# A change to a kernel

A Trainium2 kernel in raw Bass for eight cores. Each change is traced through the code before it is run; then its result is given, and at the end why.

## The inputs

From the reference program:

~~~python
kernel_name = 'mk_decoder_preln_d1_seqx_r8_67efe1'
~~~

The reference program's inputs, by name, type and shape, before any split over the cores:

~~~text
x: float32 [8, 256, 128]
ctx_1024: float32 [8, 256, 128]
mask_SxS2_ff0: float32 [256, 256]
L0_attn_qk_w: float32 [128, 256]
L0_attn_qk_b: float32 [256]
L0_attn_v_w: float32 [128, 128]
L0_attn_cproj_w: float32 [128, 128]
L0_attn_resid_gain: float32 [1, 16, 1, 1]
L0_attn_skip_gain: float32 [1, 16, 1, 1]
L0_attn_centre_gain: float32 [1, 16, 1, 1]
L0_xattn_qkv_base_w: float32 [384, 384]
L0_xattn_qkv_spline_w: float32 [384, 384, 8]
L0_xattn_qkv_scaler: float32 [384, 384]
L0_xattn_out_base_w: float32 [128, 128]
L0_xattn_out_spline_w: float32 [128, 128, 8]
L0_xattn_out_scaler: float32 [128, 128]
L0_ffn_w_gate: int32 [384, 128]
L0_ffn_w_up: int32 [384, 128]
L0_ffn_w_down: int32 [128, 384]
~~~

## The kernel

This version passes the check below. Parts that the changes do not touch are left out, as marked.

~~~python
from contextlib import ExitStack
import numpy as np
import concourse.bass as bass
from concourse import mybir
from concourse.alu_op_type import AluOpType as ALU
ACT = mybir.ActivationFunctionType
F32 = mybir.dt.float32
F32R = mybir.dt.float32r
BF16 = mybir.dt.bfloat16
I32 = mybir.dt.int32
AX = mybir.AxisListType
CORES, S, D, H = 8, 256, 128, 16
P = 128
NT = S // P
HD = D // H
HL = 4
HG = H // HL
ROWS = P // HL
NB = 8
KP = NB + 1
FT = 3
LEAST = -3.0e38
NEG = -1.0e30
EPS = 1e-5
H_GRID = 0.4
SCALE = 1.0 / float(np.sqrt(HD))
RSQRT_MAGIC = float(0x5F3759DF)
CUBIC = 3.0 / 8.0
RSQRT_SCALE = -0.5 * CUBIC**3
PLANE_ORDER = [k + n for k in range(NB // 2) for n in (0, NB // 2)]
STEPS = PLANE_ORDER[:NB // 2] + [NB] + PLANE_ORDER[NB // 2:]
def constants():
# ... lines 33 to 44 left out
    def packed(m):
        halves = (np.ascontiguousarray(m, dtype=np.float32).view(np.uint32) >> 16).astype(np.uint16)
        return halves.view(np.float32)
# ... lines 48 to 54 left out
    def by_tile(a):
        a = np.tile(np.repeat(a, 2, axis=1).T, (H, 1)).reshape(P, NT, 1, P)
        return np.concatenate([a * SCALE, a], axis=2)
# ... lines 58 to 63 left out
COL, COLS, MASKS, ROPE, UNIFORM = constants()
NCOL = COLS.shape[1]
class Event:
    def __init__(self, sem, per=1, unit=1):
        self.sem, self.per, self.unit = sem, per, unit
    def at(self, t, n=None):
        return (t * self.per + (self.per if n is None else n)) * self.unit
def build(nc, a, out):
    with ExitStack() as ctx:
        def sb(name, shape, dt=F32):
            return ctx.enter_context(nc.sbuf_tensor(name, shape, dt))
        def sem(name):
            return ctx.enter_context(nc.semaphore(name))
        def event(name, per=1, unit=1):
            return Event(sem(name), per, unit)
        def await_(eng, ev, t, n=None):
            eng.wait_ge(ev.sem, ev.at(t, n))
        banks = [ctx.enter_context(nc.psum_tensor(f"bank{n}", [P, 512], F32)) for n in range(8)]
# ... lines 82 to 84 left out
        def col(name):
            c = S + P + COL[name]
            return first[:, c:c + 1]
# ... lines 88 to 108 left out
        def kan_w(n, c):
            return spl[:, n, c] if c < NB else base[:, n]
# ... lines 111 to 124 left out
        def warm_up(pe, n, bank, start=True):
            for _ in range(n):
                nc.tensor.matmul(bank[:], idle_in[:, 0:P], idle_in[:], start=start, stop=True, skip_group_check=True)
        class Norm:
            def __init__(self, name, bank_of):
                self.bank_of = bank_of
                self.v = [sb(f"{name}_v{t}", [P, 15]) for t in range(NT)]
                self.xn = [sb(f"{name}_xn{t}", [P, D]) for t in range(NT)]
                self.xt = sb(f"{name}_xt", [P, NT, P])
                self.step = [sem(f"{name}_step{t}") for t in range(NT)]
                self.normed = event(name + "_normed")
                self.turned = event(name + "_turned")
                self.out = event(name + "_out")
            def dve(self, dve, tiles):
                def parts(t):
                    v = self.v[t]
                    return [v[:, 0:6], v[:, 6:8], v[:, 6:7], v[:, 7:8]] + [v[:, n:n + 1] for n in range(8, 15)]
# ... lines 142 to 180 left out
            def pe(self, pe, t):
                await_(pe, self.normed, t)
                nc.tensor.transpose(self.bank_of[t][:, 0:P], self.xn[t][:], ident).then_inc(self.turned.sem, 1)
            def act(self, act, t):
                await_(act, self.turned, t)
                nc.scalar.activation(self.xt[:, t], self.bank_of[t][:, 0:P], ACT.Copy, scale=RSQRT_SCALE).then_inc(self.out.sem, 1)
# ... lines 187 to 219 left out
            def heads_upto(self, u):
                return sum(len(ls) for _, _, ls, _ in self.units[:u])
            def score_bank(self, u):
                return self.score_banks[u % len(self.score_banks)]
            def turn_bank(self, u):
                return self.turn_banks[u % len(self.turn_banks)]
            def keys_of(self, t, g):
                return keys[self.quads.index((t, g)) % len(keys)]
            def pe_products(self, units, begin):
                most = max(len(self.units[u][2]) for u in units)
                for n in range(most):
                    for u in units:
                        t, g, ls, nk = self.units[u]
                        o = self.score_bank(u)[:].rearrange("p (n k) -> p n k", n=len(ls))
                        rows = slice(g * ROWS, (g + 1) * ROWS)
                        last = nc.tensor.matmul(o[:, n, :], self.q[rows, ls[n], t, :], self.k[rows, 0:nk, :].rearrange("p t k -> p (t k)"),
                                                start=(begin and n == 0), stop=True, skip_group_check=True)
                        if n == len(ls) - 1:
                            last.then_inc(self.s_ready.sem, 1)
            def pe_scores_free(self, pe, units):
                t, g, ls, nk = self.units[units[-1]]
                before = units[-1] - len(self.score_banks)
                if before >= 0:
                    pe.wait_ge(self.e_done, self.heads_upto(before + 1))
                await_(pe, self.q_ready, t, ls[-1] + 1)
                await_(pe, self.k_ready, nk - 1)
            def act_exp(self, act, u):
                t, g, ls, nk = self.units[u]
                width = nk * P
                if u >= len(probs):
                    await_(act, self.t_ready, u - len(probs))
                for n, l in enumerate(ls):
                    h = g * HL + l
                    self.act_wait_max(act, u, n)
                    at = slice(n * width, (n + 1) * width)
                    nc.scalar.activation(probs[u % len(probs)][:, at], self.score_bank(u)[:, at], ACT.Exp,
                                         bias=self.row_max[t][:, h:h + 1], scale=self.sign).then_inc(self.e_done, 1)
            def pe_turn(self, pe, u):
                t, g, ls, nk = self.units[u]
                before = u - len(self.turn_banks)
                if before >= 0:
                    self.wait_out(pe, before)
                o = self.turn_bank(u)
                for n in range(len(ls)):
                    pe.wait_ge(self.e_done, self.heads_upto(u) + n + 1)
                    for kt in range(nk):
                        c = (kt * len(ls) + n) * P
                        last = nc.tensor.transpose(o[:, c:c + P], probs[u % len(probs)][:, (n * nk + kt) * P:(n * nk + kt + 1) * P], ident)
                last.then_inc(self.t_ready.sem, 1)
            def out_parts(self, u):
                t, g, ls, nk = self.units[u]
                dst = self.keys_of(t, g)[:, 0:nk, ls[0]:ls[0] + len(ls), :].rearrange("p t l q -> p t (l q)")
                return dst, self.turn_bank(u)[:].rearrange("p (t c) -> p t c", t=nk)
            def wait_keys_free(self, eng, u):
                n = self.quads.index(self.units[u][0:2])
                if n >= len(keys):
                    eng.wait_ge(self.pv.sem, n - len(keys) + 1)
            def dve_out(self, dve, u):
                dst, src = self.out_parts(u)
                self.wait_keys_free(dve, u)
                await_(dve, self.t_ready, u)
                nc.vector.tensor_copy(dst, src).then_inc(self.out_by_dve, 1)
            def act_out(self, act, u):
                dst, src = self.out_parts(u)
                self.wait_keys_free(act, u)
                await_(act, self.t_ready, u)
                nc.scalar.activation(dst, src, ACT.Copy).then_inc(self.out_by_act, 1)
            def wait_out(self, pe, u):
                by_act = len([n for n in self.act_outs if n <= u])
                if u in self.act_outs:
                    pe.wait_ge(self.out_by_act, by_act)
                else:
                    pe.wait_ge(self.out_by_dve, u + 1 - by_act)
# ... lines 293 to 309 left out
            def act_values(self, act, t, half):
                groups = slice(half * 2, half * 2 + 2)
                await_(act, self.pv, t, half * 2 + 2)
                nc.scalar.activation(o_group[t][:, groups].rearrange("p g q -> p (g q)"), self.values_bank[:, half * 2 * P:(half + 1) * 2 * P],
                                     ACT.Copy).then_inc(self.pv_out.sem, 1)
            def pe_turn_out(self, pe, t):
                for half in range(2):
                    await_(pe, self.pv_out, t, half + 1)
                    for g in range(half * 2, half * 2 + 2):
                        last = nc.tensor.transpose(self.out_banks[t][:, g * P:(g + 1) * P], o_group[t][:, g, :], ident)
                last.then_inc(self.o_turned.sem, 1)
            def dve_divide(self, dve, t):
                await_(dve, self.o_turned, t)
                o = self.out_banks[t][:].rearrange("p (h r) -> p h r", h=H)
                nc.vector.reciprocal(rsum[t][:], o[:, :, HD]).then_inc(self.o_rsum.sem, 1)
                await_(dve, self.o_rsum, t)
                nc.vector.tensor_tensor(o_tok[t][:].rearrange("p (h d) -> p h d", h=H), o[:, :, 0:HD],
                                        rsum[t][:].unsqueeze(2).broadcast_to([P, H, HD]), ALU.mult).then_inc(self.o_norm.sem, 1)
            def pe_flip(self, pe, t):
                bank, c = self.flip_places[t]
                await_(pe, self.o_norm, t)
                nc.tensor.transpose(bank[:, c:c + P], o_tok[t][:], ident).then_inc(self.flipped.sem, 1)
            def act_flip_out(self, act, t):
                bank, c = self.flip_places[t]
                await_(act, self.flipped, t)
                nc.scalar.activation(self.o_feat[:, t], bank[:, c:c + P], ACT.Copy).then_inc(self.flipped_out.sem, 1)
        class SelfAttention(Attention):
            def pe_scores(self, pe, *units):
                self.pe_scores_free(pe, units)
                pe.wait_ge(ld["masks"], 16)
                for u in units:
                    t, g, ls, nk = self.units[u]
                    o = self.score_bank(u)[:].rearrange("p (n k) -> p n k", n=len(ls))[:, :, (nk - 1) * P:]
                    nc.tensor.matmul(o, ident_b, causal_b.unsqueeze(1).broadcast_to([P, len(ls), P]),
                                     start=True, stop=False, skip_group_check=True)
                self.pe_products(units, False)
            def dve_max(self, dve, u):
                t, g, ls, nk = self.units[u]
                h = g * HL + ls[0]
                await_(dve, self.s_ready, u)
                nc.vector.tensor_reduce(self.row_max[t][:, h:h + len(ls)], self.score_bank(u)[:].rearrange("p (n k) -> p n k", n=len(ls)),
                                        AX.X, ALU.max, negate=True).then_inc(self.s_max, 1)
            def act_wait_max(self, act, u, n):
                act.wait_ge(self.s_max, u + 1)
        class CrossAttention(Attention):
            def pe_scores(self, pe, *units):
                self.pe_scores_free(pe, units)
                self.pe_products(units, True)
            def dve_max(self, dve, u):
                t, g, ls, nk = self.units[u]
                await_(dve, self.s_ready, u)
                o = self.score_bank(u)[:].rearrange("p (n k) -> p n k", n=len(ls))
                for n, l in enumerate(ls):
                    h = g * HL + l
                    nc.vector.tensor_tensor_reduce(o[:, n, :], o[:, n, :], mask_q[:, t], -1.0, -LEAST, ALU.add, ALU.min,
                                                   self.row_max[t][:, h:h + 1]).then_inc(self.s_max, 1)
            def act_wait_max(self, act, u, n):
                act.wait_ge(self.s_max, self.heads_upto(u + 1))
        class Splines:
            def __init__(self, name, source, ready, groups, squares, temps=None, planes=None):
                self.source, self.ready_in = source, ready
                self.groups, self.per = groups, 4 // groups
                self.squares = squares
                self.u, self.far, self.near = temps or [[sb(f"{name}_{n}{t}", [P, 4, P]) for t in range(NT)] for n in ("u", "far", "near")]
                self.planes = planes or [sb(f"{name}_planes{t}", [P, KP, P]) for t in range(NT)]
                self.folded = event(name + "_folded", groups)
                self.distance = event(name + "_distance", groups)
                self.clipped = event(name + "_clipped", 2 * groups)
                self.squared = event(name + "_squared", 2)
                self.cubed = event(name + "_cubed", 4)
                self.basis = event(name + "_basis", 2)
                self.tanh_out = event(name + "_tanh_out")
                self.silu = event(name + "_silu")
                self.masked = event(name + "_masked", NB)
                self.order = STEPS
            def at(self, n):
                return slice(n * self.per, (n + 1) * self.per)
            def act_tanh(self, act, t):
                act.wait_ge(*self.ready_in(t))
                nc.scalar.activation(self.planes[t][:, NB], self.source(t), ACT.Tanh, scale=0.5).then_inc(self.tanh_out.sem, 1)
            def act_fold(self, act, t, n):
                act.wait_ge(*self.ready_in(t))
                for k in range(4)[self.at(n)]:
                    last = nc.scalar.activation(self.u[t][:, k], self.source(t), ACT.Abs, bias=col(f"fold{k}"), scale=1.0 / H_GRID)
                last.then_inc(self.folded.sem, 1)
            def act_distance(self, act, t, n):
                u = self.u[t][:, self.at(n)]
                await_(act, self.folded, t, n + 1)
                nc.scalar.activation(u, u, ACT.Abs, bias=col("minus2")).then_inc(self.distance.sem, 1)
            def act_clip(self, act, t, n):
                u = self.u[t][:, self.at(n)]
                await_(act, self.distance, t, n + 1)
                for buf, reach in ((self.far, "plus2"), (self.near, "plus1")):
                    nc.scalar.activation(buf[t][:, self.at(n)], u, ACT.Relu, bias=col(reach), scale=-1.0).then_inc(self.clipped.sem, 1)
            def part(self, i):
                return slice(2 * i, 2 * i + 2)
            def act_square(self, act, t, i):
                await_(act, self.clipped, t, 2 * (i * self.groups // 2 + 1))
                for buf, square in zip((self.far, self.near), self.squares(t, i)):
                    last = nc.scalar.activation(square, buf[t][:, self.part(i)], ACT.Square)
                last.then_inc(self.squared.sem, 1)
            def dve_silu(self, dve, t):
                await_(dve, self.tanh_out, t)
                nc.vector.scalar_tensor_tensor(out=self.planes[t][:, NB], in0=self.planes[t][:, NB], scalar=1.0, in1=self.source(t),
                                               op0=ALU.add, op1=ALU.mult).then_inc(self.silu.sem, 1)
            def dve_cubes(self, dve, t, i):
                far, near = self.far[t][:, self.part(i)], self.near[t][:, self.part(i)]
                far2, near2 = self.squares(t, i)
                await_(dve, self.squared, t, i + 1)
                nc.vector.scalar_tensor_tensor(out=far, in0=far2, scalar=1.0 / 6.0, in1=far, op0=ALU.mult, op1=ALU.mult).then_inc(self.cubed.sem, 1)
                nc.vector.scalar_tensor_tensor(out=near2, in0=near2, scalar=4.0 / 6.0, in1=near, op0=ALU.mult, op1=ALU.mult).then_inc(self.cubed.sem, 1)
            def dve_basis(self, dve, t, i):
                far = self.far[t][:, self.part(i)]
                basis, cube = self.squares(t, i)
                await_(dve, self.cubed, t, 2 * i + 2)
                nc.vector.tensor_tensor(basis, far, cube, ALU.subtract).then_inc(self.basis.sem, 1)
            def dve_planes(self, dve, t, i):
                basis, _ = self.squares(t, i)
                await_(dve, self.basis, t, i + 1)
                for n, k in enumerate(range(4)[self.part(i)]):
                    for plane, side in ((k, ALU.is_lt), (k + 4, ALU.is_ge)):
                        nc.vector.scalar_tensor_tensor(out=self.planes[t][:, plane], in0=self.source(t), scalar=H_GRID * (k - 1.5),
                                                       in1=basis[:, n], op0=side, op1=ALU.mult).then_inc(self.masked.sem, 1)
            def pe_wait(self, pe, t, n):
                if self.order[n] == NB:
                    await_(pe, self.silu, t)
                else:
                    await_(pe, self.masked, t, n + 1 - (n > self.order.index(NB)))
        x2_added = event("x2_added")
        norm1 = Norm("norm1", [banks[6], banks[7]])
        norm2 = Norm("norm2", [banks[6], banks[4]])
        norm3 = Norm("norm3", [banks[5], banks[6]])
        all_lanes, lane_pairs = tuple(range(HL)), [(0, 1), (2, 3)]
        def by_lanes(t):
            return [(t, g, ls, NT) for ls in lane_pairs for g in range(HG)]
        self_att = SelfAttention("self", [(0, g, all_lanes, 1) for g in range(HG)] + by_lanes(1),
                                 1.0, [*banks[0:3], banks[6]], banks[3:5], banks[5], [banks[5], banks[3]], [(banks[5], 0), (banks[5], 0)],
                                 (6, 10), (x2_added.sem, 1))
        cross = CrossAttention("cross", by_lanes(0) + by_lanes(1),
                               -1.0, [banks[5], banks[0], *banks[6:8]], banks[3:5], banks[1], [banks[2], banks[0]],
                               [(banks[2], 0), (banks[0], 0)], (2, 3, 6, 7, 10, 11, 14), None)
        cross.values_free = (cross.pv_out.sem, 2)
        def beside(*parts):
            halves = [bank[:].rearrange("p (n k q) -> p n k q", n=2, k=2) for bank in parts]
            return lambda t, i: (halves[i][:, 0], halves[i][:, 1])
        def in_planes(planes):
            return lambda t, i: (planes[t][:, 2 * i:2 * i + 2], planes[t][:, 4 + 2 * i:6 + 2 * i])
        ctx_kan = Splines("ctx_kan", lambda t: ctx_t[:, t * P:(t + 1) * P], lambda t: (ld["ctx"], 16), 1, beside(banks[7], banks[7]))
        x_kan = Splines("x_kan", lambda t: norm2.xt[:, t], lambda t: (norm2.out.sem, t + 1), 2, beside(banks[6], banks[7]))
        out_kan = Splines("out_kan", lambda t: cross.o_feat[:, t], lambda t: (cross.flipped_out.sem, t + 1), 2, in_planes(x_kan.planes),
                          temps=(ctx_kan.u, ctx_kan.far, ctx_kan.near), planes=ctx_kan.planes)
        v_centre = sb("v_centre", [P, NT, D])
        extra_t = sb("extra_t", [P, NT, P])
        q_projected = event("q_projected")
        k_projected = event("k_projected")
        v_done = sem("v_done")
        centre_out = sem("centre_out")
        extra = event("extra")
        extra_out = event("extra_out")
        self_proj = event("self_proj")
        q_bank, k_bank = [banks[3], banks[5]], [banks[4], banks[2]]
        v_bank = banks[7][:].rearrange("p (t n d) -> p t n d", t=NT, n=2)
        extra_bank = banks[5]
        proj_place = [banks[5][:, P:2 * P]] * NT
        qk_sin = sb("qk_sin", [P, NT, 2 * P])
        qk_cos = sb("qk_cos", [P, NT, 2 * P])
        q_roped = sb("q_roped", [P, NT, P])
        kan_done = event("kan_done")
        sin_done = event("sin_done", 2)
        cos_done = event("cos_done", 2)
        rotated = event("rotated", 2)
        roped = event("roped")
        kan_bank = [banks[0], banks[1]]
        rot_bank = [[banks[7], banks[6]], [banks[4], banks[3]]]
        kan_v = [banks[2][:, t * P:(t + 1) * P] for t in range(NT)]
        kan_v_done = event("kan_v_done")
        out_done = event("out_done")
        x3_added = event("x3_added")
        out_place = [banks[2][:, P:2 * P], banks[3][:, 0:P]]
        h = [spl[:, 2, t].rearrange("p (f q) -> p f q", f=FT) for t in range(NT)]
        silu_table = sb("silu_table", [P, 1])
        gate_done = event("gate_done")
        up_done = event("up_done")
        silu_done = event("silu_done")
        h_done = event("h_done")
        down_done = event("down_done")
        y_added = event("y_added")
        stored = event("stored", 1, 16)
        gate_bank, up_bank, down_bank = [banks[4], banks[2]], [banks[1], banks[0]], [banks[7], banks[3]]
        with nc.Block() as block:
            @block.sync
            def _(sp):
                def load_splines(r, k):
                    sp.dma_start(spl[:, r, k::4], a["spline"][:, r, k::4]).then_inc(ld_spl[r][k], 16)
                sp.dma_start(first[:], a["first"]).then_inc(ld["first"], 16)
                sp.dma_start(qk_w[:], a["qk_w"]).then_inc(ld["qk_w"], 16)
                sp.dma_start(ctx_t[:], a["ctx_t"]).then_inc(ld["ctx"], 16)
                sp.dma_start(masks[:], a["masks"]).then_inc(ld["masks"], 16)
                sp.dma_start(scaler[:, 1:3], a["scaler"][:, 1:3]).then_inc(ld["scaler"], 16)
                load_splines(1, 0)
                load_splines(2, 0)
                sp.dma_start(attn_w[:], a["attn_w"]).then_inc(ld["attn"], 16)
                load_splines(1, 1)
                sp.dma_start(uniform[:].rearrange("p t q -> p (t q)"), a["uniform"]).then_inc(ld["uniform"], 16)
                load_splines(2, 1)
                for k in (2, 3):
                    for part in (1, 2):
                        load_splines(part, k)
                sp.dma_start(base[:], a["base"]).then_inc(ld["base"], 16)
                sp.dma_start(scaler[:, 0], a["scaler"][:, 0]).then_inc(ld["scaler_x"], 16)
                for k in range(4):
                    load_splines(0, k)
                sp.dma_start(rope_c[:], a["rope"]).then_inc(ld["rope"], 16)
                sp.dma_start(mask_q[:].rearrange("p t k -> p (t k)"), a["mask_q"]).then_inc(ld["mask_q"], 16)
                sp.dma_start(out_w[:].rearrange("p c o -> p (c o)"), a["out_w"]).then_inc(ld["out"], 16)
                sp.dma_start(ffn_i[:].rearrange("p n f -> p (n f)"), a["ffn"]).then_inc(ld["ffn"], 16)
                for t in range(NT):
                    await_(sp, y_added, t)
                    sp.dma_start(out[t], x[:, t]).then_inc(stored.sem, 16)
                await_(sp, stored, NT - 1)
            @block.gpsimd
            def _(pool):
                for att in (self_att, cross):
                    nc.gpsimd.memset(att.v_aug[:], 0.0).then_inc(ones_set, 1)
                pool.wait_ge(ones_set, 2)
                for att in (self_att, cross):
                    nc.gpsimd.memset(att.v_aug[:, :, :, HD:HD + 1], 1.0).then_inc(ones_set, 1)
                def scale(r, c, dst, done):
                    pool.wait_ge(ld_spl[r][c % 4], 16)
                    nc.gpsimd.tensor_tensor(dst, spl[:, r, c], scaler[:, r], ALU.mult).then_inc(done, 1)
                pool.wait_ge(ld["scaler"], 16)
                for i, c in enumerate(PLANE_ORDER):
                    scale(1, c, kan_w(1, c), ctx_scaled)
                    scale(2, c, spl[:, 2, c], ctx_v_scaled)
                    pool.wait_ge(ctx_scaled, i + 1)
                    pool.wait_ge(ctx_v_scaled, i + 1)
                    nc.gpsimd.tensor_tensor(kan_w(1, c), kan_w(1, c), spl[:, 2, c], ALU.add).then_inc(kan_w_ready[1], 1)
                    if i == 3:
                        pool.wait_ge(ld["base"], 16)
                        nc.gpsimd.tensor_tensor(base[:, 1], base[:, 1], base[:, 2], ALU.add).then_inc(base_summed, 1)
                        pool.wait_ge(base_summed, 1)
                        nc.gpsimd.tensor_scalar(kan_w(1, NB), base[:, 1], 0.5, None, ALU.mult).then_inc(kan_w_ready[1], 1)
                pool.wait_ge(ld["scaler_x"], 16)
                for c in STEPS:
                    if c == NB:
                        nc.gpsimd.tensor_scalar(kan_w(0, NB), base[:, 0], 0.5, None, ALU.mult).then_inc(kan_w_ready[0], 1)
                    else:
                        scale(0, c, kan_w(0, c), kan_w_ready[0])
                pool.wait_ge(ld["out"], 16)
                nc.gpsimd.tensor_scalar(kan_wo[:, NB], out_w[:, NB], 0.5, None, ALU.mult).then_inc(out_w_ready, 1)
                for c in range(2):
                    nc.gpsimd.tensor_tensor(kan_wo[:, c], out_w[:, c], out_w[:, KP], ALU.mult).then_inc(out_w_ready, 1)
                await_(pool, roped, NT - 1)
                pool.wait_ge(cross.q_ready.sem, HL)
                for l in range(HL):
                    nc.gpsimd.tensor_scalar(cross.q[:, l, 1], q_roped[:, 1], col(f"lane{l}"), None, ALU.mult).then_inc(cross.q_ready.sem, 1)
                for c in range(2, NB):
                    nc.gpsimd.tensor_tensor(kan_wo[:, c], out_w[:, c], out_w[:, KP], ALU.mult).then_inc(out_w_ready, 1)
            @block.scalar
            def _(act):
                def k_out():
                    await_(act, k_projected, NT - 1)
                    await_(act, self_att.k_ready, 0)
                    nc.scalar.activation(self_att.k[:, 1], k_bank[1][:, 0:P], ACT.Identity, bias=bias_k).then_inc(self_att.k_ready.sem, 1)
                def values_out():
                    act.wait_ge(ones_set, 4)
                    act.wait_ge(v_done, 1)
                    nc.scalar.activation(self_att.v_aug[:, :, :, 0:HD], v_bank[:, :, 0].rearrange("p t (h d) -> p t h d", d=HD),
                                         ACT.Copy).then_inc(self_att.v_ready.sem, NT)
                def extra_to_sbuf():
                    await_(act, extra, 0)
                    nc.scalar.activation(extra_t[:].rearrange("p t q -> p (t q)"), extra_bank[:, 0:NT * P], ACT.Copy).then_inc(extra_out.sem, 1)
                def q_copies(t):
                    await_(act, roped, t)
                    for l in range(HL):
                        nc.scalar.activation(cross.q[:, l, t], q_roped[:, t], ACT.Copy, scale=col(f"lane{l}")).then_inc(cross.q_ready.sem, 1)
                def v_to_sbuf():
                    await_(act, kan_v_done, NT - 1)
                    for t in range(NT):
                        nc.scalar.activation(cross.v_aug[:, t, :, 0:HD], kan_v[t].rearrange("p (h d) -> p h d", d=HD),
                                             ACT.Copy).then_inc(cross.v_ready.sem, 1)
                def bring_silu():
                    nc.scalar.activation(silu_table[:], col("minus2"), ACT.Silu)
                def gate(t):
                    await_(act, gate_done, t)
                    nc.scalar.activation(h[t].rearrange("p f q -> p (f q)"), gate_bank[t][:, 0:FT * P], ACT.Silu).then_inc(silu_done.sem, 1)
                act.wait_ge(ld["first"], 16)
                ctx_kan.act_fold(act, 0, 0)
                ctx_kan.act_distance(act, 0, 0)
                for t in range(NT):
                    norm1.act(act, t)
                ctx_kan.act_clip(act, 0, 0)
                k_out()
                ctx_kan.act_fold(act, 1, 0)
                self_att.act_exp(act, 0)
                values_out()
                for u in range(1, 4):
                    self_att.act_exp(act, u)
                extra_to_sbuf()
# ... lines 609 to 704 left out
            def _(pe):
                def project(t):
                    pe.wait_ge(ld["qk_w"], 16)
                    await_(pe, norm1.out, t)
                    nc.tensor.matmul(k_bank[t][:, 0:P], qk_w[:, P:2 * P], norm1.xt[:, t], start=True, stop=True).then_inc(k_projected.sem, 1)
                    nc.tensor.matmul(q_bank[t][:, 0:P], qk_w[:, 0:P], norm1.xt[:, t], start=True, stop=True).then_inc(q_projected.sem, 1)
                def values():
                    pe.wait_ge(small_w, 1)
                    for t in range(NT):
                        last = nc.tensor.matmul(v_bank[:, t].rearrange("p n d -> p (n d)"), norm1.xt[:, t], wv2[:].rearrange("p n d -> p (n d)"),
                                                start=True, stop=True)
                    last.then_inc(v_done, 1)
                def extras():
                    pe.wait_ge(ld["uniform"], 16)
                    await_(pe, self_att.q_ready, NT - 1)
                    pe.wait_ge(centre_out, 1)
                    for t in range(NT):
                        o = extra_bank[:, t * P:(t + 1) * P]
                        nc.tensor.matmul(o, wv_skip[:], norm1.xt[:, t], start=True, stop=False)
                        for kt in range(t + 1):
                            last = nc.tensor.matmul(o, v_centre[:, kt, :], uniform[:, kt, t * P:(t + 1) * P],
                                                    start=False, stop=(kt == t))
                    last.then_inc(extra.sem, 1)
                def project_out(t):
                    await_(pe, self_att.flipped_out, t)
                    nc.tensor.matmul(proj_place[t], extra_t[:, t], w_proj, start=True, stop=False)
                    nc.tensor.matmul(proj_place[t], self_att.o_feat[:, t], w_proj, start=False, stop=True).then_inc(self_proj.sem, 1)
                def kan_qk(source, w, t, steps):
                    o = kan_bank[t]
                    for i in steps:
                        c = STEPS[i]
                        source.pe_wait(pe, t, i)
                        pe.wait_ge(kan_w_ready[w], i + 1)
                        for n in range(2):
                            last = nc.tensor.matmul(o[:, n * P:(n + 1) * P], kan_w(w, c)[:, n * D:(n + 1) * D], source.planes[t][:, c],
                                                    start=(source is ctx_kan and i == n == 0), stop=False, skip_group_check=True)
                    if source is x_kan and i == NB:
                        last.then_inc(kan_done.sem, 1)
                def kan_values(source, w, t, steps):
                    for i in steps:
                        c = STEPS[i]
                        source.pe_wait(pe, t, i)
                        pe.wait_ge(kan_w_ready[w], i + 1)
                        last = nc.tensor.matmul(kan_v[t], source.planes[t][:, c], kan_w(w, c)[:, 2 * D:3 * D],
                                                start=(source is ctx_kan and i == t == 0), stop=False, skip_group_check=True)
                    if source is x_kan and i == NB:
                        last.then_inc(kan_v_done.sem, 1)
                def rotate(t, s):
                    pe.wait_ge(ld["rope"], 16)
                    await_(pe, sin_done, t, 2 - s)
                    nc.tensor.matmul(rot_bank[t][s][:, 0:P], rope_rot, qk_sin[:, t, s * P:(s + 1) * P],
                                     start=True, stop=True).then_inc(rotated.sem, 1)
                def output(t, steps):
                    pe.wait_ge(out_w_ready, NB + 1)
                    for i in steps:
                        c = STEPS[i]
                        out_kan.pe_wait(pe, t, i)
                        last = nc.tensor.matmul(out_place[t], out_kan.planes[t][:, c], kan_wo[:, c, :],
                                                start=(i == 0), stop=(i == KP - 1), skip_group_check=True)
                        if i == KP - 1:
                            last.then_inc(out_done.sem, 1)
                def widen(n, t):
                    pe.wait_ge(ffn_ready, 1)
                    await_(pe, norm3.out, t)
                    bank, done = ((gate_bank[t], gate_done), (up_bank[t], up_done))[n]
                    for f in range(FT):
                        last = nc.tensor.matmul(bank[:, f * P:(f + 1) * P], ffn_w[:, n, f * P:(f + 1) * P], norm3.xt[:, t],
                                                start=True, stop=True)
                    last.then_inc(done.sem, 1)
                def down(t):
                    await_(pe, h_done, t)
                    for f in range(FT):
                        last = nc.tensor.matmul(down_bank[t][:, 0:D], h[t][:, f, :], ffn_w[:, 2, f * P:(f + 1) * P],
                                                start=(f == 0), stop=(f == FT - 1))
                    last.then_inc(down_done.sem, 1)
                pe.wait_ge(idle_set, 1)
                warm_up(pe, 14, banks[0])
                pe.wait_ge(ld["first"], 16)
                for t in range(NT):
                    norm1.pe(pe, t)
                warm_up(pe, 2, banks[0])
                for t in range(NT):
                    project(t)
                warm_up(pe, 3, banks[1])
                await_(pe, self_att.k_ready, 1)
                self_att.pe_scores(pe, 0, 1, 2, 3)
                values()
                warm_up(pe, 4, banks[4])
                self_att.pe_turn(pe, 0)
                self_att.pe_turn(pe, 1)
                extras()
                self_att.pe_turn(pe, 2)
                self_att.pe_scores(pe, 4, 5, 6, 7)
                self_att.pe_turn(pe, 3)
                await_(pe, extra_out, 0)
                for g in range(3):
                    self_att.pe_values(pe, 0, g)
                self_att.pe_turn(pe, 4)
                self_att.pe_values(pe, 0, 3)
                self_att.pe_turn(pe, 5)
                self_att.pe_turn_out(pe, 0)
                self_att.pe_scores(pe, 8, 9, 10, 11)
                self_att.pe_turn(pe, 6)
                self_att.pe_flip(pe, 0)
                self_att.pe_turn(pe, 7)
                project_out(0)
                self_att.pe_turn(pe, 8)
                self_att.pe_turn(pe, 9)
                self_att.pe_values(pe, 1, 0)
                self_att.pe_turn(pe, 10)
                self_att.pe_values(pe, 1, 1)
                self_att.pe_turn(pe, 11)
                warm_up(pe, 2, banks[2])
                for g in (2, 3):
                    self_att.pe_values(pe, 1, g)
                kan_qk(ctx_kan, 1, 0, range(0, 4))
                norm2.pe(pe, 0)
                self_att.pe_turn_out(pe, 1)
                kan_qk(ctx_kan, 1, 0, range(5, 9))
                self_att.pe_flip(pe, 1)
                kan_values(ctx_kan, 1, 0, range(0, 4))
                project_out(1)
                kan_values(ctx_kan, 1, 0, range(5, 9))
                kan_qk(ctx_kan, 1, 1, range(0, 4))
                kan_qk(ctx_kan, 1, 1, range(5, 9))
                await_(pe, x2_added, 1)
                norm2.pe(pe, 1)
                kan_qk(x_kan, 0, 0, range(0, 4))
                kan_qk(ctx_kan, 1, 0, [4])
                kan_values(ctx_kan, 1, 0, [4])
                kan_values(ctx_kan, 1, 1, range(0, 4))
                kan_qk(x_kan, 0, 0, range(4, 9))
                for s in (1, 0):
                    rotate(0, s)
                kan_qk(ctx_kan, 1, 1, [4])
                kan_qk(x_kan, 0, 1, range(0, 5))
                kan_values(ctx_kan, 1, 1, range(4, 9))
                kan_qk(x_kan, 0, 1, range(5, 9))
                kan_values(x_kan, 0, 0, range(0, 5))
                rotate(1, 1)
                kan_values(x_kan, 0, 0, range(5, 9))
                pe.wait_ge(ld["mask_q"], 16)
                await_(pe, cos_done, NT - 1)
                cross.pe_scores(pe, 0, 1, 2, 3)
                rotate(1, 0)
                kan_values(x_kan, 0, 1, range(0, 9))
                await_(pe, roped, NT - 1)
                cross.pe_turn(pe, 0)
                cross.pe_turn(pe, 1)
                cross.pe_scores(pe, 4, 5, 6, 7)
                cross.pe_turn(pe, 2)
                cross.pe_turn(pe, 3)
                cross.pe_turn(pe, 4)
                cross.pe_values(pe, 0, 0)
                cross.pe_turn(pe, 5)
                cross.pe_values(pe, 0, 1)
                cross.pe_scores(pe, 8, 9, 10, 11)
                cross.pe_turn(pe, 6)
                cross.pe_turn(pe, 7)
                cross.pe_values(pe, 0, 2)
                cross.pe_turn(pe, 8)
                cross.pe_values(pe, 0, 3)
                cross.pe_turn(pe, 9)
                cross.pe_turn_out(pe, 0)
                cross.pe_scores(pe, 12, 13, 14, 15)
                cross.pe_turn(pe, 10)
                cross.pe_turn(pe, 11)
                cross.pe_flip(pe, 0)
                cross.pe_turn(pe, 12)
                cross.pe_turn(pe, 13)
                cross.pe_values(pe, 1, 0)
                cross.pe_turn(pe, 14)
                cross.pe_values(pe, 1, 1)
                cross.pe_turn(pe, 15)
                cross.pe_values(pe, 1, 2)
                cross.pe_values(pe, 1, 3)
                output(0, range(0, 4))
                warm_up(pe, 1, banks[7])
                cross.pe_turn_out(pe, 1)
                warm_up(pe, 2, banks[7])
                cross.pe_flip(pe, 1)
                for i in range(4, KP):
                    output(0, range(i, i + 1))
                    warm_up(pe, 2, banks[7])
                for i in range(KP):
                    output(1, range(i, i + 1))
                    warm_up(pe, 2, banks[7])
                warm_up(pe, 8, banks[7])
                for t in range(NT):
                    await_(pe, x3_added, t)
                    norm3.pe(pe, t)
                warm_up(pe, 2, banks[7])
                for n in range(2):
                    for t in range(NT):
                        widen(n, t)
                for t in range(NT):
                    down(t)
            @block.vector
            def _(dve):
                def value_weights():
                    dve.wait_ge(ld["attn"], 16)
                    for n, dst in ((0, wv2[:, 0]), (1, wv2[:, 1]), (2, wv_skip[:])):
                        last = nc.vector.tensor_tensor(dst.rearrange("p (h d) -> p h d", d=HD), vw.rearrange("p (h d) -> p h d", d=HD),
                                                       gains[:, n, :].unsqueeze(2).broadcast_to([P, H, HD]), ALU.mult)
                    last.then_inc(small_w, 1)
                def k_out():
                    await_(dve, k_projected, 0)
                    nc.vector.tensor_scalar(self_att.k[:, 0], k_bank[0][:, 0:P], bias_k, None, ALU.add).then_inc(self_att.k_ready.sem, 1)
                def q_copies(t):
                    await_(dve, q_projected, t)
                    for l in range(HL):
                        nc.vector.tensor_scalar(self_att.q[:, l, t], q_bank[t][:, 0:P], bias_q, col(f"scaled_lane{l}"),
                                                ALU.add, ALU.mult).then_inc(self_att.q_ready.sem, 1)
                def centre():
                    await_(dve, self_att.v_ready, NT - 1)
                    nc.vector.tensor_copy(v_centre[:], v_bank[:, :, 1]).then_inc(centre_out, 1)
                def residual(t, done, place, added):
                    await_(dve, done, t)
                    nc.vector.tensor_tensor(x[:, t], x[:, t], place, ALU.add).then_inc(added.sem, 1)
                    await_(dve, added, t)
                def rope_sides(t, s):
                    at = slice(s * P, (s + 1) * P)
                    dve.wait_ge(ld["rope"], 16)
                    await_(dve, kan_done, t)
                    nc.vector.tensor_tensor(qk_sin[:, t, at], kan_bank[t][:, at], sin[:, t, at], ALU.mult).then_inc(sin_done.sem, 1)
                    nc.vector.tensor_tensor(qk_cos[:, t, at], kan_bank[t][:, at], cos[:, t, at], ALU.mult).then_inc(cos_done.sem, 1)
                def rope_sum(t, s, dst, done):
                    await_(dve, rotated, t, 2 - s)
                    await_(dve, cos_done, t, 2 - s)
                    nc.vector.tensor_tensor(dst, rot_bank[t][s][:, 0:P], qk_cos[:, t, s * P:(s + 1) * P], ALU.add).then_inc(done.sem, 1)
                def gated(t):
                    await_(dve, silu_done, t)
                    await_(dve, up_done, t)
                    nc.vector.tensor_tensor(h[t].rearrange("p f q -> p (f q)"), h[t].rearrange("p f q -> p (f q)"), up_bank[t][:, 0:FT * P],
                                            ALU.mult).then_inc(h_done.sem, 1)
                nc.vector.memset(idle_in[:], 0.0).then_inc(idle_set, 1)
                dve.wait_ge(ld["first"], 16)
                norm1.dve(dve, range(NT))
                k_out()
                q_copies(0)
                value_weights()
                for u in range(4):
                    self_att.dve_max(dve, u)
                q_copies(1)
                self_att.dve_out(dve, 0)
                centre()
                self_att.dve_out(dve, 1)
                self_att.dve_out(dve, 2)
                self_att.dve_max(dve, 4)
                self_att.dve_out(dve, 3)
                for u in range(5, 8):
                    self_att.dve_max(dve, u)
                ctx_kan.dve_cubes(dve, 0, 0)
                self_att.dve_out(dve, 4)
                ctx_kan.dve_basis(dve, 0, 0)
                ctx_kan.dve_planes(dve, 0, 0)
                self_att.dve_out(dve, 5)
                self_att.dve_divide(dve, 0)
                self_att.dve_max(dve, 8)
                self_att.dve_max(dve, 9)
                self_att.dve_out(dve, 7)
                self_att.dve_max(dve, 10)
                residual(0, self_proj, proj_place[0], x2_added)
                self_att.dve_max(dve, 11)
                self_att.dve_out(dve, 8)
                ctx_kan.dve_cubes(dve, 0, 1)
                self_att.dve_out(dve, 9)
                ctx_kan.dve_basis(dve, 0, 1)
                ctx_kan.dve_planes(dve, 0, 1)
                self_att.dve_out(dve, 11)
                norm2.dve(dve, [0])
                ctx_kan.dve_cubes(dve, 1, 0)
                ctx_kan.dve_basis(dve, 1, 0)
                self_att.dve_divide(dve, 1)
                ctx_kan.dve_planes(dve, 1, 0)
                residual(1, self_proj, proj_place[1], x2_added)
                norm2.dve(dve, [1])
                ctx_kan.dve_cubes(dve, 1, 1)
                ctx_kan.dve_basis(dve, 1, 1)
                ctx_kan.dve_planes(dve, 1, 1)
                for i in range(2):
                    x_kan.dve_cubes(dve, 0, i)
                    x_kan.dve_basis(dve, 0, i)
                    x_kan.dve_planes(dve, 0, i)
                    ctx_kan.dve_silu(dve, i)
                x_kan.dve_silu(dve, 0)
                x_kan.dve_cubes(dve, 1, 0)
                x_kan.dve_basis(dve, 1, 0)
                x_kan.dve_planes(dve, 1, 0)
                x_kan.dve_silu(dve, 1)
                x_kan.dve_cubes(dve, 1, 1)
                x_kan.dve_basis(dve, 1, 1)
                x_kan.dve_planes(dve, 1, 1)
                for s in (1, 0):
                    rope_sides(0, s)
                rope_sum(0, 1, cross.k[:, 0], cross.k_ready)
                rope_sum(0, 0, q_roped[:, 0], roped)
                rope_sides(1, 1)
                rope_sum(1, 1, cross.k[:, 1], cross.k_ready)
                rope_sides(1, 0)
                dve.wait_ge(ld["mask_q"], 16)
                cross.dve_max(dve, 0)
                rope_sum(1, 0, q_roped[:, 1], roped)
                for u in range(1, 4):
                    cross.dve_max(dve, u)
                for first_unit in (0, 4, 8):
                    cross.dve_out(dve, first_unit)
                    cross.dve_out(dve, first_unit + 1)
                    for u in range(first_unit + 4, first_unit + 6):
                        cross.dve_max(dve, u)
                    if first_unit == 8:
                        cross.dve_divide(dve, 0)
                    for u in range(first_unit + 6, first_unit + 8):
                        cross.dve_max(dve, u)
                for u in (12, 13, 15):
                    cross.dve_out(dve, u)
                dve.wait_ge(ld["ffn"], 16)
                nc.vector.tensor_scalar(ffn_w[:], ffn_i[:], float(np.float32(1.0 / 127.0)), None, ALU.mult).then_inc(ffn_ready, 1)
                out_kan.dve_cubes(dve, 0, 0)
                out_kan.dve_basis(dve, 0, 0)
                out_kan.dve_planes(dve, 0, 0)
                cross.dve_divide(dve, 1)
                out_kan.dve_cubes(dve, 0, 1)
                out_kan.dve_basis(dve, 0, 1)
                out_kan.dve_planes(dve, 0, 1)
                out_kan.dve_silu(dve, 0)
                out_kan.dve_cubes(dve, 1, 0)
                out_kan.dve_basis(dve, 1, 0)
                out_kan.dve_planes(dve, 1, 0)
                residual(0, out_done, out_place[0], x3_added)
                out_kan.dve_cubes(dve, 1, 1)
                out_kan.dve_basis(dve, 1, 1)
                out_kan.dve_planes(dve, 1, 1)
                out_kan.dve_silu(dve, 1)
                residual(1, out_done, out_place[1], x3_added)
                norm3.dve(dve, range(NT))
                for t in range(NT):
                    gated(t)
                for t in range(NT):
                    residual(t, down_done, down_bank[t][:, 0:D], y_added)
def laid_out(inputs, core):
    i = {n: np.asarray(v) for n, v in inputs.items()}
    def heads(w):
        return w.reshape(H, 3, HD, *w.shape[1:]).swapaxes(0, 1).reshape(w.shape)
    def tiles(m):
        return m.reshape(NT, P, -1).transpose(1, 0, 2).reshape(P, -1)
    def pieces(w):
        w = np.moveaxis(w, 0, -1)
        return np.moveaxis(w.reshape(-1, P, *w.shape[1:]), 0, 1)
    x = i["x"][core]
    gains = [np.tile(i[f"L0_attn_{n}_gain"].reshape(1, H), (P, 1)) for n in ("resid", "centre", "skip")]
    spline = pieces(heads(i["L0_xattn_qkv_spline_w"]))
    out_w = np.concatenate([np.moveaxis(i["L0_xattn_out_spline_w"], 0, -1), i["L0_xattn_out_base_w"].T[:, None, :],
                            i["L0_xattn_out_scaler"].T[:, None, :]], axis=1)
    mask = i["mask_SxS2_ff0"]
    w_down = i["L0_ffn_w_down"].T.reshape(FT, P, D).transpose(1, 0, 2).reshape(P, FT * P)
    arrays = {
        "first": np.concatenate([tiles(x), np.eye(P, dtype=np.float32), COLS, i["L0_attn_qk_b"].reshape(2, P).T], axis=1),
        "qk_w": i["L0_attn_qk_w"], "masks": MASKS,
        "attn_w": np.concatenate([i["L0_attn_v_w"], i["L0_attn_cproj_w"], *gains], axis=1),
        "uniform": UNIFORM, "ctx_t": i["ctx_1024"][core].T, "rope": ROPE,
        "scaler": pieces(heads(i["L0_xattn_qkv_scaler"])),
        "base": pieces(heads(i["L0_xattn_qkv_base_w"])),
        "spline": spline,
        "mask_q": tiles(mask),
        "out_w": out_w.reshape(P, -1),
        "ffn": np.concatenate([i["L0_ffn_w_gate"].T, i["L0_ffn_w_up"].T, w_down], axis=1),
    }
    return {n: np.ascontiguousarray(v) for n, v in arrays.items()}
def kernel(**inputs):
    import concourse.bacc as bacc
    from concourse.bass_utils import run_bass_kernel_spmd
    arrays = [laid_out(inputs, core) for core in range(CORES)]
    nc = bacc.Bacc("TRN2", target_bir_lowering=False, num_devices=1)
    aps = {n: nc.dram_tensor(f"in_{n}", v.shape, mybir.dt.from_np(v.dtype), kind="ExternalInput").ap() for n, v in arrays[0].items()}
    out = nc.dram_tensor("out_tokens", (NT, P, D), F32, kind="ExternalOutput").ap()
    build(nc, aps, out)
    r = run_bass_kernel_spmd(nc, [{f"in_{n}": v for n, v in m.items()} for m in arrays], core_ids=list(range(CORES)))
    return np.stack([r.results[core]["out_tokens"].reshape(S, D) for core in range(CORES)])
~~~

## The check

Each version is built for the chip and then run in the instruction-level simulator with its race detector on. The run must end, and the outputs must be finite and agree with the reference within bounds. A version can fail by a data race, a semaphore race, a deadlock, NaN or inf, wrong values, a read of memory that it has not written, or a refusal by the build. The simulator fills memory that was never written with NaN and refuses most reads of bytes that still belong to an earlier tile.

## Change 1, to the kernel above

~~~diff
--- before.py
+++ after.py
@@ -834,22 +834,23 @@
                 kan_values(ctx_kan, 1, 0, [4])
                 kan_values(ctx_kan, 1, 1, range(0, 4))
                 kan_qk(x_kan, 0, 0, range(4, 9))
+                kan_qk(ctx_kan, 1, 1, [4])
+                kan_values(ctx_kan, 1, 1, range(4, 9))
+                kan_qk(x_kan, 0, 1, range(0, 5))
+                kan_values(x_kan, 0, 0, range(0, 5))
                 for s in (1, 0):
                     rotate(0, s)
-                kan_qk(ctx_kan, 1, 1, [4])
-                kan_qk(x_kan, 0, 1, range(0, 5))
-                kan_values(ctx_kan, 1, 1, range(4, 9))
                 kan_qk(x_kan, 0, 1, range(5, 9))
-                kan_values(x_kan, 0, 0, range(0, 5))
+                kan_values(x_kan, 0, 0, range(5, 9))
                 rotate(1, 1)
-                kan_values(x_kan, 0, 0, range(5, 9))
                 pe.wait_ge(ld["mask_q"], 16)
                 await_(pe, cos_done, NT - 1)
                 cross.pe_scores(pe, 0, 1, 2, 3)
+                kan_values(x_kan, 0, 1, range(0, 5))
                 rotate(1, 0)
-                kan_values(x_kan, 0, 1, range(0, 9))
                 await_(pe, roped, NT - 1)
                 cross.pe_turn(pe, 0)
+                kan_values(x_kan, 0, 1, range(5, 9))
                 cross.pe_turn(pe, 1)
                 cross.pe_scores(pe, 4, 5, 6, 7)
                 cross.pe_turn(pe, 2)
@@ -992,11 +993,11 @@
                 x_kan.dve_basis(dve, 1, 0)
                 x_kan.dve_planes(dve, 1, 0)
                 x_kan.dve_silu(dve, 1)
+                for s in (1, 0):
+                    rope_sides(0, s)
                 x_kan.dve_cubes(dve, 1, 1)
                 x_kan.dve_basis(dve, 1, 1)
                 x_kan.dve_planes(dve, 1, 1)
-                for s in (1, 0):
-                    rope_sides(0, s)
                 rope_sum(0, 1, cross.k[:, 0], cross.k_ready)
                 rope_sum(0, 0, q_roped[:, 0], roped)
                 rope_sides(1, 1)
~~~

### Trace

1. Hunks in order.
 - PE, first part: `rotate(0, 1)` and `rotate(0, 0)` (banks 6 and 7, `sin_done`, `rotated`) move behind the ctx_kan tail, `kan_qk(x_kan, 0, 1, range(0, 5))` and `kan_values(x_kan, 0, 0, range(0, 5))`.
 - The ctx values (bank 2) go ahead of x_kan's tile 1 products (bank 1). `rotate(1, 1)` (bank 3) goes behind the last tile 0 values.
 - PE, later part: `kan_values(x_kan, 0, 1, ...)` (bank 2) splits around `rotate(1, 0)` (bank 4) and `cross.pe_turn(pe, 0)` (bank 3).
 - DVE: `rope_sides(0, 1)` and `rope_sides(0, 0)` (read bank 0, write `qk_sin`, `qk_cos`) move ahead of x_kan's `dve_cubes`, `dve_basis` and `dve_planes` for (1, 1).

2. Accumulation order. Only ctx_kan starts a bank, with `i == n == 0` for products and `i == t == 0` for values. The moved values have t=1, so start stays False, and so it does for x_kan. The Trainium skill (PSUM page) says a matmul without the first flag adds where the bit is set. Bits of bank 2 are cleared only by the early t=0 ctx matmul, so each sum holds the same terms. `kan_v_done` still rises once per tile at i=8, t=0 first. This closes.

3. Does the moved `rope_sides(0, s)` wait for something later? It waits `kan_done` ≥ 1, raised by `kan_qk(x_kan, 0, 0, range(4, 9))`. That needs x_kan silu 1 and masked 8, plus PE's earlier ctx steps. The DVE calls for all of those precede `x_kan.dve_cubes(dve, 1, 0)`. No cycle arises here.

4. Does PE wait in a cycle before the rotates? `kan_qk(x_kan, 0, 1, range(0, 5))`: STEPS is [0, 4, 1, 5, 8, 2, 6, 3, 7]. Steps 0 to 3 wait masked 9 to 12, and step 4 waits silu 2. DVE issues these in `dve_planes(1, 0)` and `dve_silu(1)`, before `rope_sides`. Steps 5 to 8 wait masked 13 to 16, which need the (1, 1) chain, on DVE behind `rope_sides(0, s)`. The printed PE and DVE waits close without a cycle.

5. Bank 0 while DVE reads it early: the next PE writes go to banks 1 and 2, then 6, 7 and 3. Cross scores touch bank 0 only behind `cos_done` ≥ 4. Ordered.

6. Bank 6: `rot_bank[0] = [banks[7], banks[6]]`, so `rotate(0, 1)` writes bank 6, columns 0:128, on `sin_done` ≥ 1. x_kan's `beside(banks[6], banks[7])` puts part i=0 in bank 6. Its last readers, `dve_planes(1, 0)`, raise masked to 12, and PE waited for 12 before the rotate. This access is covered.

7. Bank 7: `rotate(0, 0)` writes `rot_bank[0][0][:, 0:P]`, bank 7 columns 0:128, after `await_(pe, sin_done, 0, 2)`, value 2. Part i=1 of x_kan lives in the same bank: `halves[1][:, 0]` is columns 0:256 (far2) and `halves[1][:, 1]` is 256:512. For tile 1, `act_square(1, 1)` writes both, and `dve_cubes(1, 1)` reads `far2` and rewrites `near2`; basis and planes follow there.

8. Does anything put that use before the rotate? In the old order `rope_sides(0, s)` came behind `dve_planes(1, 1)` on DVE. Now DVE raises `sin_done` to 2 first and only then issues `dve_cubes(1, 1)`, which waits `squared` ≥ 4. PE's other waits before the rotate are masked ≤ 12, silu ≤ 2, `kan_w_ready`, the ctx events and `rope`. None is masked 13 to 16 or x_kan's tile 1, part 1 cubes.

9. Could the reverse order hold, with the DVE reads behind the rotate? `dve_cubes` waits only on `squared`; the `rotated` wait sits in `rope_sum(0, 1)`, after `dve_planes(1, 1)`. Neither order is enforced. When ACT runs the square is partly in left-out lines, but it cannot order these DVE reads, which follow the increment on DVE, before PE. PE can write columns 0:128 while DVE reads far2 or writes near2 or basis in that bank. The Trainium skill (PSUM page) calls same-bank access by two engines at once a collision, even at different columns.

10. Remaining places. `rotate(1, 1)` and `rotate(1, 0)` use banks 3 and 4, and `pe_turn(0)` still follows `roped` ≥ 2. The values behind `pe_turn(0)` use bank 2, which `turn_out(0)` uses later. Whether ACT's `v_to_sbuf` sits ahead of exp 0, which would make turn 0 wait for ever, is in the left-out lines and carries no weight.

11. Forecast: `rotate(0, 0)` against x_kan's tile 1, part 1 squares in bank 7 lacks an order on every schedule, and it comes earlier than the cross-attention places. Overwritten squares would also give wrong values, but the race detector should report the unordered access first.

Verdict before the run: it fails with a data race (chance of passing: 4 in 100).

### Result

The version failed with a data race.

~~~text
PsumBankConflict: PSUM bank conflict (core 0): PE WRITE(bank7) and the earlier Activation WRITE(bank7) both use PSUM bank 7, partitions 0-31, and nothing orders them: the earlier instruction is Activation instruction #101 and engine PE is only synchronized with Activation instructions through #94.
Prior Instruction I-383 : ACT Activation out=[dt.float32@bank7_set+256:[[512, 128], [1, 256]]] in=[dt.float32@x_kan_near1_set+256:[[512, 128], [1, 256]], 0, 1, 0] func=ActivationFunctionType.Square  update:S[x_kan_squared]++1
Current Instruction I-1045 :  PE Matmult wait:S[sin_done]>=2 out=[dt.float32@bank7_set:[[512, 128], [1, 128]]] in=[dt.float32@qk_sin_set:[[512, 128], [1, 128]], dt.float32@rope_c_set:[[1152, 128], [1, 128]]] start_tensor_calc=True stop_tensor_calc=True tile_size=(128, 128) tile_position=(0, 0)  update:S[rotated]++1
~~~

## Trying a fix

Steps 7 to 9 found this missing order: `rotate(0, 0)` (I-1045) waits only `sin_done` ≥ 2, so it can meet tile 1, part 1 in bank 7. The message names the Activation square of `near` (I-383, #101); PE knows Activation only through #94. PE needs `masked` 16 first.

~~~diff
--- before.py
+++ after.py
@@ -839,6 +839,7 @@
                 kan_qk(x_kan, 0, 1, range(0, 5))
                 kan_values(x_kan, 0, 0, range(0, 5))
-                for s in (1, 0):
-                    rotate(0, s)
+                rotate(0, 1)
+                await_(pe, x_kan.masked, 1)
+                rotate(0, 0)
                 kan_qk(x_kan, 0, 1, range(5, 9))
                 kan_values(x_kan, 0, 0, range(5, 9))
~~~

`await_(pe, x_kan.masked, 1)` waits for 16, behind both bank 7 squares and every DVE use of them. DVE reaches it before `rope_sum(0, 1)`, so no cycle with `rotated` arises. Bank 6 stays covered by masked 12. The remaining risk is a hidden deadlock: if ACT's left-out order puts `v_to_sbuf` before exp 0, turn 0 waits for values 5 to 8 behind itself. That likely decides the run. Chance of passing: 69 in 100.

The patched version passed the check.

The run confirms that `masked` 16 closes the order, a cure at its source, though not run on a chip. PE now holds the products of steps 5 to 8 until the last plane, an overlap given up; `rotate(0, 0)` behind `kan_qk(x_kan, 0, 1, range(5, 9))` would have that wait already. "waits only `sin_done` ≥ 2" omits `ld["rope"]`. The deadlock risk, a guess at left-out ACT lines, did not come true.

## Why change 1 failed

The rule is on the PSUM page of the Trainium skill: two engines in one bank and quadrant at once collide, disjoint columns included. Before the change, `rope_sides(0, s)` stood behind `x_kan.dve_planes(dve, 1, 1)`, so its increment implied that the squares were finished with. A chip could be harmed, with a `PSUM_COLLISION` error and mostly dropped ACT writes, when the accesses coincide; not run.

The trace in hindsight. The forecast was right, and steps 7 to 9 decided it. The message names the ACT square write rather than the DVE accesses that step 9 put first; the missing order is the same, and step 7 had listed that write. Step 9 left ACT's timing to omitted lines; the message settles how far PE was synchronized.

False: step 2, "Bits of bank 2 are cleared only by the early t=0 ctx matmul". `warm_up(pe, 2, banks[2])` also clears them, before the sums start. Its conclusion stands.

Step 10's doubt about `v_to_sbuf` is settled by the patched version, which keeps the values split around `cross.pe_turn(pe, 0)` and ran to the end in the simulator.

To carry over. When a producer is moved ahead of other work on its engine, list what else its semaphore used to imply. For each PSUM bank that the released consumer reads or writes, check that some remaining wait still covers every other engine's earlier access to that bank in the same quadrants, whatever the columns.
